# A change to a kernel

A Trainium2 kernel in raw Bass. Each change is traced through the code before it is run; then its result is given, and at the end why.

## The inputs

The reference program's inputs, by name, type and shape:

~~~text
x: float32 [2, 1024, 256]
ctx_768: float32 [2, 154, 192]
L0_attn_Wq: float32 [256, 256]
L0_attn_bq: float32 [256]
L0_attn_Wk: float32 [256, 256]
L0_attn_bk: float32 [256]
L0_attn_Wv: float32 [256, 256]
L0_attn_bv: float32 [256]
L0_attn_Wf: float32 [256, 256]
L0_attn_bf: float32 [256]
L0_xattn_Wq: float32 [256, 256]
L0_xattn_bq: float32 [256]
L0_xattn_Wk: float32 [192, 256]
L0_xattn_bk: float32 [256]
L0_xattn_Wv: float32 [192, 256]
L0_xattn_bv: float32 [256]
L0_xattn_Wo: float32 [256, 256]
L0_xattn_bo: float32 [256]
L0_ffn_router_w: float32 [256, 8]
L0_ffn_w1: float32 [8, 256, 704]
L0_ffn_v1: float32 [8, 256, 704]
L0_ffn_w2: float32 [8, 704, 256]
L0_ffn_bias: float32 [256]
L1_attn_W_qkv: float32 [256, 768]
L1_attn_b_qkv: float32 [768]
L1_attn_W_out: float32 [256, 256]
L1_attn_b_out: float32 [256]
L1_xattn_wq: float32 [256, 256]
L1_xattn_bq: float32 [256]
L1_xattn_wk: float32 [192, 256]
L1_xattn_bk: float32 [256]
L1_xattn_wv: float32 [192, 256]
L1_xattn_bv: float32 [256]
L1_xattn_wo: float32 [256, 256]
L1_xattn_bo: float32 [256]
L1_ffn_g1: float32 [256]
L1_ffn_Wq: float32 [256, 256]
L1_ffn_Wdkv: float32 [256, 128]
L1_ffn_Wuk: float32 [128, 256]
L1_ffn_Wuv: float32 [128, 256]
L1_ffn_Wo: float32 [256, 256]
L1_ffn_g2: float32 [256]
L1_ffn_gate_w: float32 [256, 8]
L1_ffn_w1: float32 [8, 256, 512]
L1_ffn_w2: float32 [8, 512, 256]
~~~

## The kernel

This version passes the check below. Parts that the changes do not touch are left out, as marked.

~~~python
from contextlib import ExitStack
import numpy as np
import concourse.bass as bass
from concourse import mybir
F32 = mybir.dt.float32
BF16 = mybir.dt.bfloat16
I32 = mybir.dt.int32
U32 = mybir.dt.uint32
ACT = mybir.ActivationFunctionType
ALU = mybir.AluOpType
AX = mybir.AxisListType
ds = bass.ds
P = 128
NB, S, D = 2, 1024, 256
# ... lines 15 to 33 left out
NPLACE = 4
def wait(eng, sem, value, start=0):
    if isinstance(value, int) and value <= 0:
        return
    eng.wait_ge(sem, start + value)
def hold(eng, sem, value, marker):
    eng.wait_ge(sem, value)
    eng.sem_inc(marker, 1)
def attention_steps(mode, keys):
    steps = []
    for qh in range(2):
        blocks = range(-(-keys // P))
        if mode == "bwd":
            blocks = [b for b in reversed(blocks) if b >= 4 * qh]
        elif mode in ("fwd", "causal"):
            blocks = [b for b in blocks if b < 4 * qh + 4]
        blocks = list(blocks)
        for kb in blocks:
            c0, c1, diag = 0, 512, None
            d = kb - 4 * qh
            if mode in ("fwd", "causal") and d >= 0:
                c0, diag = d * P, d * P
            if mode == "bwd" and d < 4:
# ... lines 57 to 77 stand in the diff
        for kind, left in kinds.items():
            if left:
                eng, us, lag, needs = tasks[kind, left[0]]
                needs = [x for x in needs if x in tasks]
                if all(x in end for x in needs):
                    start = max([free.get(eng, 0.0)] + [end[x] for x in needs])
                    ready.append((start, eng, (kind, left[0])))
        first = min(ready)
        near = [x for x in ready if x[1] == first[1] and x[0] <= first[0] + 0.1]
        start, eng, key = max(near, key=lambda x: tail_of(x[2]))
        _, us, lag, _ = tasks[key]
        free[eng] = start + us
        end[key] = start + us + lag
        order.setdefault(eng, []).append(key)
        kinds[key[0]].pop(0)
    return order, max(free.values())
class SelfAttention:
# ... lines 95 to 130 left out
    def plan(self):
        score = [sum(0.03 + max(0.05, w / 2400) + (0.06 if diag is not None else 0) for _ in range(HG))
# ... lines 133 to 244 left out
class CrossAttention:
    LEAD = 8.0
    def __init__(self, name, clip, q_scr, n):
# ... lines 248 to 252 left out
        kinds = ("F", "S") if clip else ("S",)
        self.parts = [(kind, n) for n in range(self.tiles) for kind in kinds]
# ... lines 255 to 363 left out
def build_decoder(nc, a, out):
    stack = ExitStack()
    with stack:
        words = 52900
        arena = stack.enter_context(nc.sbuf_tensor("arena", [P, words], F32))
# ... lines 369 to 371 left out
        def sem(name):
            if name not in sems:
                sems[name] = stack.enter_context(nc.semaphore(name))
            return sems[name]
        top = [0]
        def take(n):
            top[0] += n
            assert top[0] <= words, top[0]
            return arena[:, top[0] - n:top[0]]
        x_tok = take(NT * D).rearrange("p (t d) -> p t d", t=NT)
        ident = take(P)
        identb = take(P // 2).bitcast(BF16)
        mask_right = take(P // 2).bitcast(BF16)
        mask_left = take(P // 2).bitcast(BF16)
        lower = take(P // 2).bitcast(BF16)
        onesb = take(P // 2).bitcast(BF16)
# ... lines 388 to 393 stand in the diff
        tile_expert = take(NTILE).bitcast(I32)
        tile_no = take(NTILE)
        wslots = [take(2576) for _ in range(2)]
        tok_base = top[0]
        o_tok = take(NT * D)
        ats_base = top[0]
        ats = take(TPB * D).rearrange("p (t d) -> p t d", t=TPB)
        att = take(TPB * D).rearrange("p (t c q) -> p t c q", t=TPB, c=DC)
        w2_low = arena[:, tok_base:top[0]]
        r_tok = take(TPB * D).rearrange("p (t d) -> p t d", t=TPB)
        xts_flat = take(DC * S)
# ... lines 405 to 448 left out
        places = w2_high[:, 0:NPLACE * 768].bitcast(BF16).rearrange("p (s k t) -> p s k t", s=NPLACE, k=3)
        rest = arena[:, rest_base:rest_base + NPLACE * 512].rearrange("p (s t) -> p s t", s=NPLACE)
# ... lines 451 to 467 left out
        stage_done = sem("stage_done")
# ... lines 469 to 496 left out
        def load_weights(sp, n):
            if n < len(wdefs):
                for dst, src in wdefs[n]:
                    sp.dma_start(dst, src, allow_slow_non_contiguous=True).then_inc(sem(f"weights{n}"), 16)
        def weights_ready(eng, n):
            eng.wait_ge(sem(f"weights{n}"), 16 * len(wdefs[n]))
        def setup_pool(pool):
            c0 = sem("const_base")
# ... lines 505 to 509 left out
            nc.gpsimd.memset(eps_col, 1e-5)
# ... lines 511 to 531 left out
        def setup_sp(sp):
            load_weights(sp, 0)
        stages.append(("setup", {"pool": setup_pool, "sp": setup_sp}))
        def load_queries(sp, at, g):
            s, i = at.groups[g]
            row = 0
            for n, _ in PARTS:
                sp.dma_start(q_all[s][row:row + 16 * n, i].rearrange("r c h t -> r c (h t)"),
                             at.q_scr[s, i // NB, i % NB].rearrange("c (r h) t -> r c (h t)", h=HG)[0:16 * n])\
                    .then_inc(sem(f"att_ld{g}"), 16)
                row += 16 * n
        def load_group(sp, at, g):
            s, i = at.groups[g]
            q, k = stk[g % 3]
            done = sem(f"att_ld{g % 3}")
# ... lines 547 to 555 left out
                        .then_inc(done, 16)
                row += 16 * n
            if at.alibi:
                sp.dma_start(q[STK:STK + 6].rearrange("r c h t -> r c (h t)"), a["alibi_q"][s, i]).then_inc(done, 16)
                sp.dma_start(k[STK:STK + 6, :, :], a["alibi_k"][s, i]).then_inc(done, 16)
        def load_first(sp, at):
            if at.keys < S:
                load_queries(sp, at, 0)
            else:
                load_group(sp, at, 0)
        def token_stage(name, wn, source, norm, rms, outs, w, x_out=True, h_rows=None, final=False,
# ... lines 567 to 572 stand in the diff
            units = []
            for half in range(n_halves):
                for o in outs:
                    if o[0] in ("latent", "logits"):
                        units.append((o[0], o, None, half))
                    elif o[0] in ("qk", "klat"):
                        units += [(o[0], o, f, half) for f in range(2)]
                    elif o[0] in ("v", "vlat"):
                        units += [(o[0], o, None, p) for p in (2 * half, 2 * half + 1)]
            per = len(units) // n_halves
            qk_no = {}
# ... lines 584 to 586 left out
            nqk = len(qk_no)
            lats = {u: n for n, u in enumerate(u for u, x in enumerate(units) if x[0] == "latent")}
            n_work = 2 if has_in else 4
            def make_plan():
                tasks = {}
                def task(eng, kind, n, us, lag, *needs):
                    tasks[kind, n] = (eng, us, lag, needs)
                normed = "norm" if rms is None else "rms"
                for h in range(0 if has_in else n_halves):
                    task("SP", "xin", h, 0.5, 2.5)
                if context:
                    task("SP", "cload", 0, 4.0, 3.0, ("xin", n_halves - 1))
                for p in range(n_pairs if has_in else 0):
                    if source == "proj":
# ... lines 601 to 606 left out
                    task("DVE", "add", p, 0.75 if source == "proj" else 1.9, 0.15, ("prj", p), ("load", p),
                         (normed if not norm else "norm", p - 4), ("more", p - 4))
                    task("DVE", "moments", p, 1.25, 0.15, ("add", p), ("square", p - 4))
                    if norm:
                        if source == "proj":
# ... lines 612 to 614 left out
                        task("DVE", "norm", p, 0.85 if source == "proj" else 1.1, 0.15, ("spread", p), ("root", p))
                    if rms is not None:
# ... lines 617 to 625 left out
                    if between_sp:
# ... lines 627 to 629 left out
                for u, (kind, o, f, part) in enumerate(units):
# ... lines 631 to 634 left out
                    task("PE", "unit", u, {"klat": 0.9, "vlat": 0.9, "logits": 1.6}.get(kind, 1.75), 0.2, *needs)
# ... lines 636 to 638 left out
                    elif u in qk_no:
                        before = [v for v, n in qk_no.items() if n == qk_no[u] - NPLACE]
# ... lines 641 to 649 left out
                if context:
                    context.tasks(task)
                return list_order(tasks)
# ... lines 653 to 658 left out
            def tr_row(u):
                return x_tok[:, u, :] if rms is None else h_row(u)
            def stored(n):
                return 32 * (n // NPLACE)
            def half_end(half):
                return per * (half + 1)
            plan, plan_us = make_plan()
            def load_xt(sp, half):
                sp.dma_start(xts_all[:, :, 512 * half:512 * half + 512],
                             a["xT"][:, 512 * half:512 * half + 512].rearrange("(c p) t -> p c t", p=P))\
                    .then_inc(t(f"xt_in{half}"), 16)
            def store_unit(sp, u):
                kind, o, f, half = units[u]
                n = qk_no[u]
                sp.wait_ge(t("third"), n + 1)
                for j in range(2):
# ... lines 675 to 681 stand in the diff
                for k in range(2):
                    sp.dma_start(gathered[:, k, ring(p), :],
                                 y_rows[1 + k * T + 256 * p:1 + k * T + 256 * p + 256, :]
                                 .rearrange("(t p) d -> p t d", p=P)).then_inc(t(f"rows{p % 4}"), 16)
            def store_rows(sp, p):
                rows = x_tok if rms is None else h_rows
                sp.wait_ge(t("xs" if rms is None else "h"), 2 * p + 2)
                sp.dma_start(x_rows[256 * p:256 * p + 256, :].rearrange("(t p) d -> p t d", p=P), rows[:, tiles(p), :])\
                    .then_inc(sem(f"{name}_rows_out"), 16)
            def store_out(sp, p):
                sp.wait_ge(t("xs"), 2 * p + 2)
# ... lines 693 to 699 stand in the diff
                for kind, n in plan.get("SP", []):
                    if kind == "xin":
# ... lines 702 to 717 stand in the diff
                    elif kind == "cstore":
# ... lines 719 to 728 stand in the diff
                pool.wait_ge(t("second"), n + 1)
                nc.gpsimd.tensor_tensor(places[:, s, 2, :], rest[:, s, :], places[:, s, 1, :],
                                        ALU.subtract).then_inc(t("third"), 1)
            def pool_norm(pool, p):
                hold(pool, t("mv"), 2 * p + 2, t("held_pool"))
                nc.gpsimd.tensor_scalar(rstd[:, 0, ring(p)], mv[:, 0, ring(p), 1], 1e-5, None, ALU.add)\
                    .then_inc(t("pool_n"), 1)
                pool.wait_ge(t("pool_n"), 2 * p + 1)
                nc.gpsimd.tensor_tensor(rstd[:, 0, ring(p)], rstd[:, 0, ring(p)], halves[:, 0:2], ALU.pow)\
                    .then_inc(t("pool_n"), 1)
            def pool_rms(pool, p):
# ... lines 740 to 756 left out
            def pool_prog(pool):
                for kind, n in plan.get("POOL", []):
# ... lines 759 to 766 left out
                    elif kind == "cthird":
                        context.pool_third(pool, n)
# ... lines 769 to 776 left out
            def act_att(act, p):
                act.wait_ge(t("tra_ps"), p + 1)
                wait(act, t("prj_ps"), p - 3)
                nc.scalar.activation(att[:, ring(p), :, :].rearrange("p t c q -> p (t c q)"),
                                     bank[p % 2][:, :], ACT.Copy).then_inc(t("att"), 1)
            def act_root(act, p):
                act.wait_ge(t("mv"), 2 * p + 2)
                nc.scalar.activation(rstd[:, 0, ring(p)], mv[:, 0, ring(p), 1], ACT.Sqrt,
                                     bias=eps_col[:, 0:1]).then_inc(t("root"), 1)
            def act_xts(act, p):
                act.wait_ge(t("trx_ps"), p + 1)
                if p >= 4:
                    act.wait_ge(t("work_ps"), half_end(p // 2 - 2))
                at0 = 256 * (p % 4)
                nc.scalar.activation(xts[:, :, at0:at0 + 256].rearrange("p c (t q) -> p c t q", t=2),
                                     bank[4 + p % 2][:, :].rearrange("p (t c q) -> p t c q", t=2, c=DC)
                                     .rearrange("p t c q -> p c t q"), ACT.Copy).then_inc(t("xts"), 1)
            def act_first(act, u):
                kind, o, f, half = units[u]
# ... lines 796 to 802 stand in the diff
                else:
                    nc.scalar.activation(places[:, s, 0, :], work_bank(u)[:, :], ACT.Copy).then_inc(t("first"), 1)
            def act_second(act, u):
                n = qk_no[u]
                s = n % NPLACE
                act.wait_ge(t("rest_u"), n + 1)
                nc.scalar.activation(places[:, s, 1, :], rest[:, s, :], ACT.Copy).then_inc(t("second"), 1)
            def act_latent(act, u):
                half = units[u][3]
                act.wait_ge(t("work_ps"), u + 1)
                if half >= 2:
# ... lines 814 to 819 stand in the diff
                    if kind == "rows":
                        stage_rows(act, n)
                    elif kind == "att":
                        act_att(act, n)
                    elif kind == "root":
                        act_root(act, n)
                    elif kind == "xts":
                        act_xts(act, n)
                    elif kind == "latent":
                        act_latent(act, n)
                    elif kind == "first":
# ... lines 831 to 833 left out
                    elif kind == "cfirst":
                        context.act_first(act, n)
                    elif kind == "csecond":
                        context.act_second(act, n)
            def pe_tra(pe, p):
                pe.wait_ge(t("ats"), p + 1)
                wait(pe, t("att"), p - 1)
# ... lines 841 to 845 left out
            def pe_prj(pe, p):
                pe.wait_ge(t("att"), p + 1)
                wait(pe, t("r"), p - 1)
# ... lines 849 to 853 left out
            def pe_trx(pe, p):
                pe.wait_ge(t("xs" if rms is None else "h"), 2 * p + 2)
                wait(pe, t("xts"), p - 1)
# ... lines 857 to 863 left out
            def pe_unit(pe, u):
# ... lines 865 to 867 left out
                if u % per == 0:
                    if has_in:
# ... lines 870 to 872 left out
                wait(pe, t("work_free"), u + 1 - n_work)
                xt = xts[:, :, half % 2 * 512:half % 2 * 512 + 512] if has_in else \
# ... lines 875 to 900 left out
            def pe_prog(pe):
                weights_ready(pe, wn)
                for kind, n in plan.get("PE", []):
# ... lines 904 to 911 left out
                    elif kind == "ckey":
                        context.pe_keys(pe, n)
                    elif kind == "cvalue":
                        context.pe_values(pe, n)
            def dve_add(dve, p):
# ... lines 917 to 921 left out
                if source == "proj":
# ... lines 923 to 944 left out
            def dve_norm(dve, p):
                if source == "comb":
# ... lines 947 to 963 left out
            def dve_unit(dve, u):
                kind, o, f, half = units[u]
                ps = work_bank(u)
                if kind == "latent":
                    dve.wait_ge(t("lat"), lats[u] + 1)
                    dve.wait_ge(t("work_free"), u)
                    dve.sem_inc(t("work_free"), 1)
                elif kind in ("qk", "klat"):
                    n = qk_no[u]
                    s = n % NPLACE
                    dve.wait_ge(t("work_ps"), u + 1)
                    dve.wait_ge(t("first"), n + 1)
                    wait(dve, t("third"), n + 1 - NPLACE)
                    bias = o[2] if kind == "qk" else None
                    if bias is None:
                        nc.vector.tensor_tensor(rest[:, s, :], ps[:, :], places[:, s, 0, :], ALU.subtract)\
                            .then_inc(t("rest_u"), 1)
                    else:
                        nc.vector.scalar_tensor_tensor(out=rest[:, s, :], in0=ps[:, :], scalar=bias[:, f:f + 1],
                                                       in1=places[:, s, 0, :], op0=ALU.add, op1=ALU.subtract)\
                            .then_inc(t("rest_u"), 1)
                    dve.wait_ge(t("rest_u"), n + 1)
                    dve.sem_inc(t("work_free"), 1)
# ... lines 987 to 1002 left out
            def dve_prog(dve):
                if wn is not None:
                    weights_ready(dve, wn)
                for kind, n in plan.get("DVE", []):
# ... lines 1007 to 1014 left out
                        dve_norm(dve, n)
                    elif kind == "again":
                        dve_moments(dve, n, 1, [x_tok[:, u, :] for u in (2 * n, 2 * n + 1)], t("xs"), 2 * n + 2, "mv2")
                    elif kind == "rms":
                        dve_rms(dve, n)
                    elif kind == "evict":
                        dve_unit(dve, n)
                    elif kind == "cclear":
                        context.dve_clear(dve)
                    elif kind == "cbias":
                        context.dve_bias(dve, n)
                    elif kind == "crest":
# ... lines 1027 to 1033 stand in the diff
        def load_context_rows(sp):
            ct = ats.rearrange("p t d -> p (t d)")[:, 0:2 * NB * SC].rearrange("p (c t) -> p c t", c=2)
            for c, n in enumerate((P, CW - P)):
                sp.dma_start(ct[0:n, c, :], a["ctxT"][c * P:c * P + n, :]).then_inc(sem("ctx_in"), 16)
        class ContextPart:
            def __init__(self, wn):
                self.wn = wn
                self.ct = ats.rearrange("p t d -> p (t d)")[:, 0:2 * NB * SC].rearrange("p (c t) -> p c t", c=2)
                self.vx = o_tok.rearrange("p (l g b n w) -> p l g b n w", l=2, g=4, b=NB, n=2)
                self.rows = (P, CW - P)
                self.n_tok = NB * SC
                self.kunits = [(l, f) for l in range(2) for f in range(2)]
                self.vunits = [(l, b, kb) for l in range(2) for b in range(NB) for kb in range(2)]
            def t(self, n):
                return sem(f"ctx_{n}")
            def tasks(self, task):
# ... lines 1050 to 1061 left out
            def load(self, sp):
                load_context_rows(sp)
                load_weights(sp, self.wn)
                sp.dma_start(x_tok, a["x"].rearrange("b (t p) d -> p (b t) d", p=P)).then_inc(sem("x_loaded"), 16)
            def store(self, sp, n):
                t, (l, f) = self.t, self.kunits[n]
                sp.wait_ge(t("third"), n + 1)
                for j in range(2):
                    for b in range(NB):
                        sp.dma_start(kx_scr[l][f, :, j * NB + b, :].rearrange("(k r) t -> r k t", k=3),
                                     parts[j * 64:j * 64 + 64, n % 2, :, b * SC:b * SC + SC])\
                            .then_inc(t(f"scr{n % 2}"), 16)
            def store_values(self, sp):
                t = self.t
                sp.wait_ge(t("v"), len(self.vunits))
                sp.wait_ge(t("columns"), 1 + HG)
# ... lines 1078 to 1083 stand in the diff
            def pe_keys(self, pe, n):
                t, ct, (l, f) = self.t, self.ct, self.kunits[n]
                if n == 0:
                    weights_ready(pe, self.wn)
                    pe.wait_ge(t("in"), 32)
                wait(pe, t("u"), n - 1)
                for c in range(2):
                    last = nc.tensor.matmul(bank[n % 2][:, 0:self.n_tok],
                                            w_ctx[l]["wk"][0:self.rows[c], c, f * P:f * P + P],
                                            ct[0:self.rows[c], c, :], start=(c == 0), stop=(c == 1))
                last.then_inc(t("k_ps"), 1)
            def pe_values(self, pe, n):
                t, ct, (l, b, kb) = self.t, self.ct, self.vunits[n]
                wait(pe, t("v"), n - 1)
# ... lines 1098 to 1110 left out
            def act_first(self, act, n):
                t, s = self.t, n % 2
                act.wait_ge(t("u"), n + 1)
                wait(act, t(f"scr{s}"), (n // 2) * 64)
# ... lines 1115 to 1136 left out
            def dve_bias(self, dve, n):
                t, s, (l, f) = self.t, n % 2, self.kunits[n]
                if n == 0:
                    weights_ready(dve, self.wn)
                wait(dve, t("third"), n - 1)
# ... lines 1142 to 1149 left out
            def dve_values(self, dve, n):
# ... lines 1151 to 1153 left out
                if kb == 0:
                    for g in range(4):
                        last = nc.vector.tensor_tensor(
                            vx[:, l, g, b, 0, :].rearrange("p (h w) -> p h w", h=HG)[:, :, 0:HD],
                            bank[2 + n % 2][:, 64 * g:64 * g + 64].rearrange("p (h w) -> p h w", h=HG),
                            bv[:, g], ALU.add)
                else:
                    for h in range(HG):
                        r0, r1 = 32 * h, 32 * h + FEW
                        last = nc.vector.tensor_tensor(
                            vx[r0:r1, l, :, b, 1, r0:r0 + HD],
# ... lines 1165 to 1170 stand in the diff
            for p in range(0, NT, 4):
# ... lines 1172 to 1177 stand in the diff
            for s in range(2):
                row = 0
                for n_parts, part in PARTS:
                    for r in range(n_parts):
                        sp.dma_start(k_all[s][row:row + 16, :, :, 0:SC].rearrange("p h i t -> p (h i) t"),
                                     kx_scr[n][s].rearrange("(r h) i t -> r (h i) t", h=HG)
                                     [16 * part:16 * part + 16]).then_inc(done, 16)
                        row += 16
                sp.dma_start(k_all[s][STK:STK + 3, :, :, 0:SC].rearrange("p h i t -> p (h i) t"),
                             a["ones_x"].rearrange("p i (h t) -> p (i h) t", t=SC)).then_inc(done, 16)
        def context_loaded(eng, n):
            eng.wait_ge(sem(f"context{n}"), 16 * 15)
        def self_attention_stage(at, bias=None, extra_sp=None):
            def t(n):
                return sem(f"att_{n}")
# ... lines 1193 to 1208 left out
            def sp_prog(sp):
# ... lines 1210 to 1236 left out
            def pool_prog(pool):
# ... lines 1238 to 1243 left out
                for j in range(4):
                    pool_split(pool, j)
                    if j == 0 and bias:
                        add_bias(pool, *bias)
# ... lines 1248 to 1252 left out
            def pe_max(pe, j, n):
# ... lines 1254 to 1262 left out
                wait(pe, t("taken"), turn - 1)
                dst = region(turn)
                dcol = {"fwd": width - P, "causal": width - P, "bwd": 0}.get(mode)
                pitch = {4: max(P, width if width in (P, 2 * P) else P), 2: 512, 1: 1024}[len(heads)]
                for n_h, h in enumerate(heads):
                    base = n_h * pitch
                    for lo in range(0, width, 512):
                        hi = min(width, lo + 512)
                        masked = on_pe and dcol is not None and lo <= dcol < hi
# ... lines 1272 to 1277 left out
            def pe_scores(pe, k, n):
# ... lines 1279 to 1288 left out
                wait(pe, t("p"), no - 2)
                width = c1 - c0
                for n_h, h in enumerate(heads):
                    b = bank[st_bank[no % 3]]
                    at0 = n_h * width
                    last = nc.tensor.matmul(b[:, at0:at0 + width], kk[0:rows, h, kb * P:kb * P + P],
                                            q[0:rows, qh, h, c0:c1], start=True, stop=diag is None)
                    if diag is not None:
# ... lines 1297 to 1300 left out
            def pe_values(pe, k):
                j, kb, c0, c1, diag, first, end = at.steps[k]
                g, qh = at.jobs[j]
                if first:
                    if qh == 0:
                        pe.wait_ge(t("vs"), g + 1)
                    wait(pe, t("o_sb"), j)
# ... lines 1308 to 1316 left out
            def pe_move_out(pe, j):
                turn = at.turn["OT", j]
                pe.wait_ge(t("o_sb"), j + 1)
                wait(pe, t("taken"), turn - 1)
# ... lines 1321 to 1323 left out
            def pe_prog(pe):
# ... lines 1325 to 1336 left out
            def act_prog(act):
                for k, (j, kb, c0, c1, diag, first, end) in enumerate(at.steps):
                    wait(act, t("pv"), k - 3)
# ... lines 1340 to 1347 left out
            def dve_max(dve, j, n):
# ... lines 1349 to 1352 left out
                if at.adds(j, n):
# ... lines 1354 to 1357 left out
                    wait(dve, t("taken"), turn - 1)
# ... lines 1359 to 1375 left out
            def dve_move_max(dve, j):
                turn = at.turn["MT", j]
                dve.wait_ge(t("a_ps"), turn + 1)
                wait(dve, t("m_parts"), j - 1)
                nc.vector.tensor_scalar(m_f2[j % 2][0:32, :], region(turn)[0:32, 0:P], -1.0, None, ALU.mult)\
                    .then_inc(t("taken"), 1)
            def pool_split(pool, j):
                m, parts = m_f2[j % 2], m_parts2[j % 2]
                pool.wait_ge(t("taken"), at.turn["MT", j] + 1)
                wait(pool, t(f"mld{j % 2}"), 48 * (j // 2))
# ... lines 1386 to 1409 left out
            def dve_prog(dve):
# ... lines 1411 to 1421 left out
            stages.append((at.name, {"sp": sp_prog, "pool": pool_prog, "pe": pe_prog, "act": act_prog, "dve": dve_prog}))
        def cross_attention_stage(at, bias=None):
            def t(n):
                return sem(f"att_{n}")
# ... lines 1426 to 1435 left out
            def place(j, n):
# ... lines 1437 to 1444 left out
            def sp_prog(sp):
# ... lines 1446 to 1453 left out
            def pool_split(pool, j):
# ... lines 1455 to 1463 left out
                wait(pool, t(f"mld{j % 2}"), 48 * (j // 2))
# ... lines 1465 to 1473 left out
            def pool_prog(pool):
# ... lines 1475 to 1477 left out
                for j in range(len(at.jobs)):
                    pool_split(pool, j)
                    if j == 1 and bias:
                        add_bias(pool, *bias)
            def pe_max(pe, j, n):
# ... lines 1483 to 1487 left out
                wait(pe, t("taken"), turn - 1)
# ... lines 1489 to 1492 left out
            def pe_scores(pe, j, n):
# ... lines 1494 to 1501 left out
                wait(pe, t("p"), no - 2)
# ... lines 1503 to 1512 left out
            def pe_values(pe, j, tail):
                g, qh = at.jobs[j]
                s, i = at.groups[g]
                values = v_cross[:, 2 * s + i // NB, i % NB, tail, :]
                if not tail:
                    wait(pe, t("o_sb"), j)
                if at.clip:
                    pe.wait_ge(t("clip"), j * at.tiles + HG + tail)
                else:
                    pe.wait_ge(t("p"), at.part(j, "S", HG - 1 + tail) + 1)
                if tail:
                    last = nc.tensor.matmul(bank[o_bank][:, :], values, place(j, HG), start=False, stop=True)
                else:
                    for h in range(HG):
                        last = nc.tensor.matmul(bank[o_bank][32 * h:32 * h + 32, :], values[:, 32 * h:32 * h + 32],
                                                place(j, h), start=True, stop=False)
# ... lines 1529 to 1533 left out
            def pe_move_out(pe, j):
                turn = at.turn["OT", j]
                pe.wait_ge(t("o_sb"), j + 1)
                wait(pe, t("taken"), turn - 1)
# ... lines 1538 to 1540 left out
            def pe_prog(pe):
# ... lines 1542 to 1554 left out
            def act_exp(act, j, n):
# ... lines 1556 to 1559 left out
                if kind == "F":
                    no_f = j * at.tiles + tile
                    wait(act, t("clip"), no_f - nf + 1)
                    nc.scalar.activation(floors[no_f % nf], src, ACT.Exp, bias=minus_clamp[:, 0:1], scale=QSCALE)\
                        .then_inc(t("p"), 1)
                else:
                    if tile == 0:
                        wait(act, t("pv"), 2 * (j - 2))
                    nc.scalar.activation(place(j, tile), src, ACT.Exp, scale=QSCALE).then_inc(t("p"), 1)
            def act_prog(act):
# ... lines 1570 to 1581 left out
            def dve_move_max(dve, j):
                turn = at.turn["MT", j]
                dve.wait_ge(t("a_ps"), turn + 1)
                wait(dve, t("m_parts"), j - 1)
# ... lines 1586 to 1591 left out
            def dve_clip(dve, j, n):
                dve.wait_ge(t("p"), at.part(j, "S", n) + 1)
                nc.vector.scalar_tensor_tensor(out=place(j, n), in0=place(j, n), scalar=1.0,
# ... lines 1595 to 1608 left out
            def dve_prog(dve):
# ... lines 1610 to 1620 left out
            stages.append((at.name, {"sp": sp_prog, "pool": pool_prog, "pe": pe_prog, "act": act_prog, "dve": dve_prog}))
        scratch = arena[:, route_base:route_base + 20 * NT * NX]
        def routing_stage(name, soft_all, before, experts, extra_sp=None):
            def t(n):
                return sem(f"route_{n}")
# ... lines 1626 to 1658 left out
            def dve_prog(dve):
# ... lines 1660 to 1665 left out
                for src, m, oh in ((lg, m1, oh1), (lg2, m2, oh2)):
# ... lines 1667 to 1671 left out
                    if oh is oh1:
# ... lines 1673 to 1739 left out
            def pe_prog(pe):
# ... lines 1741 to 1751 left out
            def act_prog(act):
# ... lines 1753 to 1755 left out
            def pool_prog(pool):
                nc.gpsimd.iota(count_i, pattern=[[1, P]], base=0, channel_multiplier=0)
                nc.gpsimd.iota(kt_i, pattern=[[1, 2 * NT]], base=0, channel_multiplier=0)
                nc.gpsimd.iota(spare_i, pattern=[[P, NTILE]], base=1 + 2 * T, channel_multiplier=1)
                nc.gpsimd.iota(lane_i, pattern=[[1, 1]], base=1, channel_multiplier=1).then_inc(t("iota"), 1)
                pool.wait_ge(t("iota"), 1)
                nc.gpsimd.tensor_copy(count_b, count_i).then_inc(t("counts"), 1)
                nc.gpsimd.tensor_copy(kt_f, kt_i).then_inc(t("counts"), 1)
                nc.gpsimd.tensor_copy(spare, spare_i).then_inc(t("counts"), 1)
                nc.gpsimd.tensor_copy(lane_f, lane_i).then_inc(t("counts"), 1)
                pool.wait_ge(sem(f"{before}_rows_out"), 16 * NT // 2)
# ... lines 1767 to 1773 stand in the diff
        def fetch_rows(name, n):
            nc.gpsimd.indirect_dma_start(
                out=fetched[:, n % 2, :], out_offset=None, in_=x_rows,
                in_offset=bass.IndirectOffsetOnAxis(ap=row_ids[:, 0, n:n + 1].bitcast(U32), axis=0))\
                .then_inc(sem(f"{name}_in{n % 2}"), 16)
        def expert_stage(name, gated, F, wu, w2, weights_wait, bias=None, extra_sp=None):
            def t(n):
                return sem(f"experts_{n}")
            nf = (F + P - 1) // P
            fw = [min(P, F - n * P) for n in range(nf)]
            half = F // 2 if F > 512 else F
# ... lines 1785 to 1795 left out
            def t_in(s):
                return sem(f"{name}_in{s}")
            def t_out(s):
                return sem(f"{name}_out{s}")
# ... lines 1800 to 1804 left out
            def release(pool, n):
                pool.wait_ge(t_out(n % 2), 16 * (n // 2 + 1))
                pool.sem_inc(t(f"free{n % 2}"), 1)
            def pool_prog(pool):
                for s in range(2):
                    pool.sem_inc(t(f"free{s}"), 1)
                for n in range(NTILE):
                    if n >= 4:
                        release(pool, n - 4)
                    if n + 2 < NTILE:
                        pool.wait_ge(t("xT_ps"), n + 1)
                        fetch_rows(name, n + 2)
                    if n >= 2:
                        scatter(pool, n - 2)
                    if bias and n == 4:
                        add_bias(pool, *bias)
                release(pool, NTILE - 4)
# ... lines 1822 to 1827 stand in the diff
                for s in range(2):
                    sp.wait_ge(t_out(s), 16 * ((NTILE + 1 - s) // 2))
            def pe_xt(pe, n, s, n2):
                pe.wait_ge(t_in(s), 16 * (n2 + 1))
                wait(pe, t("xT"), n)
                for c in range(DC):
                    last = nc.tensor.transpose(bank[6][:, c * P:c * P + P], xin[:, s, c * P:c * P + P], ident)
                last.then_inc(t("xT_ps"), 1)
            def pe_up(pe, n, s):
                e = pe.value_load(tile_expert[0:1, ds(n, 1)], min_val=0, max_val=NX - 1)
                pe.wait_ge(t("xT"), n + 1)
                wait(pe, t("g" if gated else "h"), n)
                for w in range(2 if gated else 1):
                    if w == 1:
                        wait(pe, t("h"), n)
# ... lines 1843 to 1849 left out
            def pe_ht(pe, n):
                pe.wait_ge(t("h"), n + 1)
                wait(pe, t("hT"), n)
# ... lines 1853 to 1856 left out
            def pe_down(pe, n, s):
                e = pe.value_load(tile_expert[0:1, ds(n, 1)], min_val=0, max_val=NX - 1)
                pe.wait_ge(t("hT"), n + 1)
                wait(pe, t("y"), n, 1)
# ... lines 1861 to 1865 left out
            def pe_prog(pe):
                weights_wait(pe)
                pe.sem_inc(t("y_ps"), 1)
# ... lines 1869 to 1890 left out
            def act_xt(act, n, s):
                act.wait_ge(t("xT_ps"), n + 1)
                wait(act, t("up"), (n - 1) * up)
                nc.scalar.activation(xT[:, s, :, :].rearrange("p c q -> p (c q)"), bank[6][:, 0:D], ACT.Copy)\
                    .then_inc(t("xT"), 1)
            def act_hidden(act, n):
                act.wait_ge(t("up"), n * up + 1)
                if gated:
                    wait(act, t("h"), n)
# ... lines 1900 to 1902 left out
                else:
                    wait(act, t("hT_ps"), n)
                    nc.scalar.activation(hs, bank[0][:, 0:F], ACT.Silu).then_inc(t("h"), 1)
            def act_out(act, n, s, n2):
                act.wait_ge(t("y_ps"), 1 + n + 1)
                wait(act, t(f"free{s}"), n2, 1)
                nc.scalar.activation(yo[:, s, :], bank[7][:, 0:D], ACT.Copy).then_inc(t("y"), 1)
            def act_prog(act):
                act.sem_inc(t("y"), 1)
# ... lines 1912 to 1927 left out
            def dve_tile(dve, n, s):
                if gated:
                    dve.wait_ge(t("g"), n + 1)
                    dve.wait_ge(t("up"), n * up + 2)
                    wait(dve, t("hT_ps"), n)
# ... lines 1933 to 1936 left out
                dve.wait_ge(t("hT_ps"), n + 1)
                wait(dve, t("y_ps"), n - 1, 1)
                whole = F // P
                last = nc.vector.tensor_copy(hT[:, s, 0:whole, :].rearrange("p n q -> p (n q)"),
                                             psum[:, 2048:2048 + whole * P])
                if whole < nf:
                    last = nc.vector.tensor_copy(hT[0:fw[whole], s, whole, :],
                                                 psum[0:fw[whole], 2048 + whole * P:2048 + whole * P + P])
                last.then_inc(t("hT"), 1)
            def dve_prog(dve):
                dve_tile(dve, 0, 0)
# ... lines 1948 to 1954 stand in the diff
        v = weights(("mat", g("L0_attn_Wq")), ("mat", g("L0_attn_Wk")), ("mat", g("L0_attn_Wv")),
                    ("row", g("L0_attn_bv")), ("col", g("L0_attn_bq")), ("col", g("L0_attn_bk")))
        W["t0"] = dict(zip(("wq", "wk", "wv", "bv", "bq", "bk"), v))
        v = weights(("mat", g("L0_xattn_Wk")), ("mat", g("L0_xattn_Wv")), ("row", g("L0_xattn_bv")),
                    ("col", g("L0_xattn_bk")),
                    ("mat", g("L1_xattn_wk")), ("mat", g("L1_xattn_wv")), ("col", g("L1_xattn_bk")))
        w_ctx = [dict(zip(("wk", "wv", "bv", "bk"), v[0:4])), dict(zip(("wk", "wv", "bk"), v[4:7]))]
        bvx1 = floor_t.rearrange("p h q -> p (h q)")[:, 0:D]
        wdefs[-1].append((bvx1, g("L1_xattn_bv").partition_broadcast(P)))
        w_ctx[1]["bv"] = bvx1
        v = weights(("mat", g("L0_attn_Wf")), ("row", g("L0_attn_bf")), ("mat", g("L0_xattn_Wq")), ("col", g("L0_xattn_bq")))
# ... lines 1966 to 1989 left out
        def up_weights0(sp, first, end):
            for e in range(first, end):
                for w, src in enumerate((g("L0_ffn_w1"), g("L0_ffn_v1"))):
                    sp.dma_start(wu0[:, e, :, w, :], src[e].rearrange("(c p) f -> p c f", p=P)).then_inc(sem("up0"), 16)
            if end == NX:
                down_weights0(sp, (4, 5))
        def down_weights0(sp, chunks):
            for n in chunks:
                r = min(P, F0 - n * P)
                sp.dma_start(w2_0[n][0:r, :, :], g("L0_ffn_w2")[:, n * P:n * P + r, :].rearrange("e p d -> p e d"))\
                    .then_inc(sem("down0"), 16)
        def weights1(sp, e):
            sp.dma_start(wu1[:, e, :, 0, :], g("L1_ffn_w1")[e].rearrange("(c p) f -> p c f", p=P))\
                .then_inc(sem("up1"), 16)
            for n in range(4 if e == NX - 1 else 0):
                sp.dma_start(w2_1[n], g("L1_ffn_w2")[:, n * P:n * P + P, :].rearrange("e p d -> p e d"))\
                    .then_inc(sem("down1"), 16)
        def weights0_wait(pe):
            pe.wait_ge(sem("up0"), 16 * 2 * NX)
            pe.wait_ge(sem("down0"), 16 * 6)
        def weights1_wait(pe):
            pe.wait_ge(sem("up1"), 16 * NX)
            pe.wait_ge(sem("down1"), 16 * 4)
# ... lines 2013 to 2018 left out
        token_stage("t0", 0, "x", False, None,
                    [("qk", w["wq"], w["bq"], q_halves), ("qk", w["wk"], w["bk"], k_scr),
                     ("v", w["wv"], w["bv"])], w, following=at0, context=ContextPart(1))
        self_attention_stage(at0, (2, W["t1"]["brow"]), lambda sp: load_weights(sp, 2))
        w = W["t1"]
        token_stage("t1", 2, "proj", True, None, [("qk", w["wq"], w["bq"], q_halves)], w,
# ... lines 2025 to 2027 left out
        token_stage("t2", 3, "proj", True, None, [("logits", w["router"], logits)], w,
                    between_sp=lambda sp, p: up_weights0(sp, p, p + 1), next_weights=False)
        routing_stage("rt0", True, "t2", "ex0", lambda sp: down_weights0(sp, (0, 1, 2, 3)))
        expert_stage("ex0", True, F0, wu0, w2_0, weights0_wait, (4, W["t3"]["brow"]),
                     lambda sp: load_weights(sp, 4))
        w = W["t3"]
        token_stage("t3", 4, "comb", True, None,
# ... lines 2035 to 2038 left out
        token_stage("t4", 5, "proj", True, None, [("qk", w["wq"], w["bq"], q_halves)], w,
# ... lines 2040 to 2042 left out
        token_stage("t5", 6, "proj", True, w["g1"],
# ... lines 2044 to 2047 left out
        token_stage("t6", 7, "proj", False, w["g2"], [("logits", w["router"], logits)], w, x_out="add",
                    h_rows=v_tok.rearrange("p (t d) -> p t d", t=NT), between_sp=weights1)
        routing_stage("rt1", False, "t6", "ex1")
        expert_stage("ex1", False, F1, wu1, w2_1, weights1_wait)
        token_stage("t7", None, "comb", True, None, [], {}, x_out=False, final=True)
        family = {"t": "tok_", "c": "ctx_", "a": "att_", "x": "att_", "m": "att_", "r": "route_", "e": "experts_"}
        def run(eng, key):
            for n, (name, progs) in enumerate(stages):
                if n:
                    eng.wait_ge(stage_done, 5 * n)
                    if key == "pool":
                        kind = family.get(stages[n - 1][0][0])
                        for other, handle in sems.items():
                            if kind and other.startswith(kind):
                                eng.sem_clear(handle)
# ... lines 2063 to 2069 stand in the diff
            run(sp, "sp")
        @block.tensor
        def _(pe):
            run(pe, "pe")
        @block.scalar
        def _(act):
            run(act, "act")
        @block.vector
        def _(dve):
            run(dve, "dve")
        @block.gpsimd
# ... lines 2081 to 2130 left out
~~~

## The check

Each version is built for the chip and then run in the instruction-level simulator with its race detector on. The run must end, and the outputs must be finite and agree with the reference within bounds. A version can fail by a data race, a semaphore race, a deadlock, NaN or inf, wrong values, a read of memory that it has not written, or a refusal by the build. The simulator fills memory that was never written with NaN and refuses most reads of bytes that still belong to an earlier tile. The race detector takes semaphore waits and drains, with what follows from them, as order. Queue order serves between TensorE's matmuls and transposes, except in the row-tile case below; on another engine it does not order a compute instruction's write after an earlier compute instruction's read, whatever the distance. It also counts as data races, when nothing orders them, two engines on one PSUM bank and 32-partition quadrant, reads included; two matmuls from different row tiles of one tiling mode into one bank and quadrant; and two Pool instructions in which different Q7 cores both read or both write the same 16 partitions, the cores being counted from each operand's start partition. A wait on an engine's compute instruction covers its earlier compute instructions. Most reads of SBUF or PSUM bytes last written under another tensor's name are refused, padding included.

## Change 1, to the kernel above

~~~diff
--- before.py
+++ after.py
@@ -57,21 +57,24 @@
                 c1, diag = (d + 1) * P, d * P
             steps.append((qh, kb, min(kb * P, keys - P), c0, c1, diag, kb == blocks[0], kb == blocks[-1]))
     return steps
+def lag_of(tasks, key):
+    return tasks[key][2]
 def list_order(tasks):
     tail = {}
     def tail_of(key):
         if key not in tail:
-            tail[key] = 0.0
-            tail[key] = tasks[key][1] + tasks[key][2] + max([tail_of(x) for x in users[key]], default=0.0)
+            tail[key] = tasks[key][1] + max([lag + tail_of(x) for x, lag in users[key]], default=tasks[key][2])
         return tail[key]
     users = {key: [] for key in tasks}
+    kinds = {}
     for key, (eng, us, lag, needs) in tasks.items():
         for x in needs:
             if x in tasks:
-                users[x].append(key)
-    kinds = {}
-    for kind, n in tasks:
-        kinds.setdefault(kind, []).append(n)
+                users[x].append((key, lag_of(tasks, x)))
+        same = kinds.setdefault(key[0], [])
+        if same:
+            users[key[0], same[-1]].append((key, 0.0))
+        same.append(key[1])
     free, end, order = {}, {}, {}
     while any(kinds.values()):
         ready = []
@@ -388,6 +391,7 @@
         pick_max = take(P // 2).bitcast(BF16)
         minus_clamp = take(1)
         eps_col = take(1)
+        idle_col = take(1)
         halves = take(16)
         expert_rank = take(NT * NX).rearrange("p (t e) -> p t e", t=NT)
         gate_w = take(2 * NT).rearrange("p (k t) -> p k t", k=2)
@@ -567,6 +571,8 @@
                         early_sp=None, following=None, between_sp=None, next_weights=True, context=None):
             def t(n):
                 return sem(f"tok_{n}")
+            def out_sem(place):
+                return sem(f"{name}_out{place}")
             wo = w.get("wo")
             has_in = source != "x"
             n_pairs, n_halves = NT // 2, NT // 4
@@ -675,7 +681,7 @@
                     dst = o[-1][f, j, half // 2]
                     rows = dst[half % 2] if len(dst.shape) == 3 else dst[:, half % 2 * 512:half % 2 * 512 + 512]
                     sp.dma_start(rows.rearrange("(k r) t -> r k t", k=3),
-                                 places[j * 64:j * 64 + 64, n % NPLACE, :, :]).then_inc(t(f"scr{n % NPLACE}"), 16)
+                                 places[j * 64:j * 64 + 64, n % NPLACE, :, :]).then_inc(out_sem(n % NPLACE), 16)
             def load_rows(sp, p):
                 if p >= 4:
                     sp.wait_ge(t("r"), p - 3)
@@ -693,7 +699,7 @@
                 sp.dma_start(out[p // 4, p % 4 * 256:p % 4 * 256 + 256, :].rearrange("(t p) d -> p t d", p=P),
                              x_tok[:, tiles(p), :]).then_inc(t("out"), 16)
             def sp_prog(sp):
-                if wn is not None and has_in and next_weights:
+                if wn is not None and source == "proj" and next_weights:
                     load_weights(sp, wn + 1)
                 if early_sp:
                     early_sp(sp)
@@ -702,16 +708,19 @@
                         load_xt(sp, n)
                     elif kind == "load":
                         load_rows(sp, n)
+                        if n == 3 and wn is not None and next_weights:
+                            load_weights(sp, wn + 1)
                     elif kind == "keep":
-                        between_sp(sp, n)
                         store_rows(sp, n)
+                        if n + 1 < n_pairs:
+                            between_sp(sp, n)
                     elif kind == "final":
                         store_out(sp, n)
                     elif kind == "store":
                         store_unit(sp, n)
                     elif kind == "ahead":
                         for place in range(NPLACE):
-                            wait(sp, t(f"scr{place}"), stored(nqk // 2))
+                            wait(sp, out_sem(place), stored(nqk // 2))
                         load_first(sp, following)
                     elif kind == "cload":
                         context.load(sp)
@@ -719,10 +728,15 @@
                         context.store(sp, n)
                 if final:
                     sp.wait_ge(t("out"), 16 * n_pairs)
-                for place in range(NPLACE if nqk else 0):
-                    sp.wait_ge(t(f"scr{place}"), stored(nqk))
                 if context:
                     context.store_values(sp)
+            def sp_stored(sp):
+                for place in range(NPLACE if nqk else 0):
+                    sp.wait_ge(out_sem(place), stored(nqk))
+                if context:
+                    context.stored(sp)
+                if between_sp:
+                    between_sp(sp, n_pairs - 1)
             def pool_third(pool, u):
                 n = qk_no[u]
                 s = n % NPLACE
@@ -796,7 +810,7 @@
                 n = qk_no[u]
                 s = n % NPLACE
                 act.wait_ge(t("work_ps"), u + 1)
-                wait(act, t(f"scr{s}"), stored(n))
+                wait(act, out_sem(s), stored(n))
                 if kind == "qk" and o[2] is not None:
                     nc.scalar.activation(places[:, s, 0, :], work_bank(u)[:, :], ACT.Identity,
                                          bias=o[2][:, f:f + 1]).then_inc(t("first"), 1)
@@ -814,6 +828,8 @@
                     act.wait_ge(t("work_ps"), half_end(half - 2))
                 nc.scalar.activation(lat[:, half % 2, :], work_bank(u)[:, :], ACT.Copy).then_inc(t("lat"), 1)
             def act_prog(act):
+                if source == "comb":
+                    nc.scalar.activation(idle_col, eps_col[:, 0:1], ACT.Sqrt).then_inc(t("table"), 1)
                 if wn is not None:
                     weights_ready(act, wn)
                 for kind, n in plan.get("ACT", []):
@@ -1027,7 +1043,7 @@
                         context.dve_rest(dve, n)
                     elif kind == "cmove":
                         context.dve_values(dve, n)
-            progs = {"sp": sp_prog, "dve": dve_prog, "pool": pool_prog, "act": act_prog}
+            progs = {"sp": sp_prog, "dve": dve_prog, "pool": pool_prog, "act": act_prog, "sp_behind": sp_stored}
             if units or source == "proj":
                 progs["pe"] = pe_prog
             stages.append((name, progs))
@@ -1078,6 +1094,8 @@
                 for l in range(2):
                     sp.dma_start(vx_scr[l], self.vx[:, l].rearrange("p g b n w -> p (g b n w)"))\
                         .then_inc(t("vstored"), 16)
+            def stored(self, sp):
+                t = self.t
                 sp.wait_ge(t("vstored"), 16 * 2)
                 for s in range(2):
                     sp.wait_ge(t(f"scr{s}"), 16 * 4 * 2)
@@ -1165,6 +1183,7 @@
                             bank[2 + n % 2][r0:r1, 0:64].rearrange("p (g w) -> p g w", g=4),
                             bv[r0:r1, :, h], ALU.add)
                 last.then_inc(t("v"), 1)
+        biased = [0]
         def add_bias(pool, n, row):
             weights_ready(pool, n)
             pool.wait_ge(sem("x_loaded"), 16)
@@ -1172,6 +1191,7 @@
                 nc.gpsimd.tensor_tensor(x_tok[:, p:p + 4, :], x_tok[:, p:p + 4, :],
                                         row.unsqueeze(1).to_broadcast([P, 4, D]), ALU.add)\
                     .then_inc(sem("bias_added"), 1)
+                biased[0] += 1
         def load_context(sp, n):
             done = sem(f"context{n}")
             sp.dma_start(v_cross.rearrange("p g b n w -> p (g b n w)"), vx_scr[n]).then_inc(done, 16)
@@ -1767,7 +1787,7 @@
                 pool.wait_ge(t("x_id"), 1)
                 fetch_rows(experts, 0)
                 fetch_rows(experts, 1)
-            progs = {"dve": dve_prog, "pe": pe_prog, "act": act_prog, "pool": pool_prog}
+            progs = {"dve": dve_prog, "pe": pe_prog, "act": act_prog, "pool": pool_prog, "undrained": "pool"}
             if extra_sp:
                 progs["sp"] = extra_sp
             stages.append((name, progs))
@@ -1822,6 +1842,8 @@
                 scatter(pool, NTILE - 2)
                 release(pool, NTILE - 3)
                 scatter(pool, NTILE - 1)
+                if bias:
+                    pool.wait_ge(sem("bias_added"), biased[0])
             def sp_prog(sp):
                 if extra_sp:
                     extra_sp(sp)
@@ -1948,7 +1970,8 @@
                 with dve.Fori(0, (NTILE - 1) // 2) as i:
                     dve_tile(dve, 2 * i + 1, 1)
                     dve_tile(dve, 2 * i + 2, 0)
-            progs = {"sp": sp_prog, "pool": pool_prog, "pe": pe_prog, "act": act_prog, "dve": dve_prog}
+            progs = {"sp": sp_prog, "pool": pool_prog, "pe": pe_prog, "act": act_prog, "dve": dve_prog,
+                     "undrained": "pool"}
             stages.append((name, progs))
         g = a.get
         W = {}
@@ -2063,7 +2086,12 @@
                 if key in progs:
                     progs[key](eng)
                 if n + 1 < len(stages):
-                    eng.drain().then_inc(stage_done, 1)
+                    if key == progs.get("undrained"):
+                        eng.sem_inc(stage_done, 1)
+                    else:
+                        eng.drain().then_inc(stage_done, 1)
+                if f"{key}_behind" in progs:
+                    progs[f"{key}_behind"](eng)
         block = stack.enter_context(nc.Block())
         @block.sync
         def _(sp):
~~~

### Trace

1. Hunks in order.
- `list_order`: tail weights change, and a zero-lag same-kind chain is added. Every token stage's engine order may change.
- `idle_col = take(1)`: one arena word, shifting later buffers.
- `out_sem`: `tok_scr{place}` becomes `{name}_out{place}` in `store_unit`, the "ahead" wait and `act_first`.
- `sp_prog`: "comb" stages load the next weights after load 3. "keep" stores rows first, then calls `between_sp`, except for the last pair.
- `sp_stored` (`sp_behind`): out waits, `context.stored` and the last `between_sp` run behind the SP stage increment.
- `act_prog`: an early Sqrt into `idle_col`, incrementing `tok_table`.
- `biased`: a build-time count, with a final `bias_added` wait in the expert Pool program.
- Routing and expert stages: Pool signals by `sem_inc` instead of a drain.

2. Does the new `list_order` build? `users` is filled for all keys before the loop. `users[key[0], same[-1]]` is the earlier key of that kind, so it exists. The entries are `(key, lag)` pairs, and `tail_of` unpacks `for x, lag`. The old guard `tail[key] = 0.0` against cycles is gone. A cycle of needs plus same-kind successors would have left `ready` empty in the passing scheduler too, which pops each kind in insertion order. The graph is therefore acyclic and the recursion ends.

3. Can the new order deadlock? A task is placed only when its needs have an `end`, so each engine's order is a prefix of one common topological order. Within a kind the order stays 0, 1, 2..., so counts such as `wait_ge(t("work_ps"), u + 1)` keep their meaning. A fault needs a run-time wait missing from the needs. The printed add task lists `("prj", p)`, `("norm", p - 4)` and `("more", p - 4)`, which matches ring reuse. The needs at 601-649 are partly left out and cannot settle more.

4. `idle_col`: `take(1)` returns `arena[:, a:a+1]`, a [128,1] fp32 operand. `eps_col` was set by Pool in setup, before stage_done. ACT reads and writes SBUF legally, and `activation` without bias already appears in `act_exp`. It runs in t3 and t7, and the two writes are separated by ACT's own drains and stage waits. `tok_table` has no waiter. Its t3 increment precedes ACT's drain, and Pool clears `tok_` only after `stage_done` 5n. Word offsets keep bf16 views 4-byte aligned. The arena total cannot be formed; growth is 4 bytes.

5. Semaphore names. Token stages clear names starting `tok_`, and `t0_out0` does not match, so SP waiting on it after signalling cannot lose its value. Each stage has its own name, so no old counts leak in. Expert names are `ex0_out0`, which are distinct. For t0, two qk outputs × 2 f × 4 halves give 16 units and 4 per place, so `stored(16)` = 128. Each unit posts 2 DMAs × 16 = 32, and 4 × 32 = 128. "ahead" waits for `stored(8)` = 64. `act_first` with n=5 waits for `t0_out1` ≥ 32, the sum from n=1 alone, since store 5 needs `third` ≥ 6, which follows that `first`. The counts agree.

6. `context.stored` waits on `ctx_vstored` ≥ 32 and `ctx_scr{s}` ≥ 128. Could Pool clear these meanwhile? t0 maps to `tok_`; `ctx_` belongs only to a stage starting with "c", and context work is now part of t0. 2 kunits per slot × 2 × 2 DMAs × 16 = 128, as waited for. `t = self.t` is defined again in the new method.

7. Do later SP loads overtake the stores in DRAM? SP order is drain, increment, `sp_stored`, then the next program. Its loads of `q_scr`, `kx_scr` and `vx_scr` are issued after full counts are seen. That is the completion-semaphore wait the Trainium skill's page on DMA bandwidth and descriptors asks for between dependent DMAs. Closed.

8. What about the SBUF sources still being read? After the early signal, store DMAs may still read `places` (in `w2_high`), `parts` and, for t0, `o_tok`, while the other engines enter attention. SP had already preloaded group 0 by "ahead" during the token stage, so PE and DVE can begin the maximum. DVE writes `m_f2`, and Pool writes `m_parts2` in `pool_split`. The `mld` waits at `48 * (j // 2)` show DMAs carrying the maximum parts; such a load issued by SP would fall behind `sp_stored`, holding back scores and exponentials. `add_bias(pool, 2, ...)` needs weights 2, loaded by SP later still, and writes `x_tok`, not a store source. The addresses of `m_f2`, `m_parts2` and `parts` and the start of the attention programs are left out. No printed line shows an overlap, but this is the most exposed place.

9. Moved `between_sp`. n_pairs = 8, so calls 0..6 follow `store_rows` and call 7 follows the signal. For t2, call 7 loads expert 7, then chunks 4 and 5. `up0` totals 16·2·8 = 256, and `down0` gets 2 + 4 chunks against 16·6 = 96. For t6, `weights1` with e=7 adds four `down1` DMAs, waited at 64. Neither name is cleared. Every load is issued later than before, so it meets no earlier reader. `t2_rows_out` still gets 8·16 = 128, awaited as `16 * NT // 2` = 128. Only t2 and t6 print a `between_sp`.

10. Weights in "comb". For t3, load p=3 has no `r` wait, since only p ≥ 4 has one, so weights 5 are always reached. The guard changed to `source == "proj"`. A "load" task in a proj stage would double the count, but `load_rows` fetches `gathered` from `y_rows`, the comb source, and the add task treats "prj" and "load" as alternatives. t7 has `wn` None. Closed as far as printed.

11. Pool undrained in routing. The engine work is four iotas and four copies. `wait_ge(t("iota"), 1)` covers the iotas. The copies increment `route_counts` up to 4; their consumers (left out) must wait before building row ids, and `pool.wait_ge(t("x_id"), 1)` then orders Pool behind DVE. The two fetches complete on `ex0_in0` and `ex0_in1`, which PE awaits and no clear touches. A sequencer increment may overtake engine work, as the Trainium skill's PSUM page warns of a trailing nop, so closure depends on `counts` being fully awaited. That wait is unseen, though the data needs all four tables.

12. Pool undrained in the expert stage. Its compute is `add_bias` only. Each call makes NT/4 = 4 increments and adds 4 to `biased[0]`. Pool programs are traced in stage order, in Python loops at these calls, so at ex0's end `biased[0]` is exactly every increment so far. `bias_added` is never cleared. The wait orders the x_tok writes before `sem_inc(stage_done, 1)`. ex1 has no bias. Fetches are awaited by PE at `t_in`, and scatters by SP at `16 * ((NTILE + 1 - s) // 2)`. `experts_free{s}`: one start increment plus releases 0..NTILE-3; ACT's last tile needs release NTILE-3, so all are consumed before ACT's drain and Pool's later clear.

13. `stage_done`: each engine still adds one per stage and nobody enters stage n+1 before 5(n+1), so no foreign increment can meet a wait. Only a key equal to `"pool"` matches `progs.get("undrained")`.

14. Forecast: each removed drain or wait has a visible replacement in count and name. The riskiest new access is the next stage's early writes against store DMAs still reading `places` and `parts`. SP waiting on `out_sem(place)` before its next loads closes most of it. The remainder would be a data race through left-out addresses. Second is the unseen `counts` wait. A pass is the likelier result.

Verdict before the run: it passes the check (chance of passing: 76 in 100).

### Result

The version passed the check.

## Why change 1 passed

A near version failed with a data race:

~~~text
RaceCondition: Single-core race (core 0)
READ(arena) without proper synchronization with prior op WRITE(arena) which is Pool instruction #276, but this READ is only synchronized with Pool instructions through #265.
Prior Instruction I-21844 :  PL TensorTensor wait:S[x_loaded]>=16 out=[dt.float32@arena_set:[[52900, 128], [1, 1024]]] in=[dt.float32@arena_set:[[52900, 128], [1, 1024]], dt.float32@arena_set+6661:[[52900, 128], [0, 4], [1, 256]]] op=AluOpType.add  update:S[bias_added]++1
[cut]
~~~

From that version to this one:

~~~diff
--- before.py
+++ after.py
@@ -1184,4 +1184,5 @@
                             bv[r0:r1, :, h], ALU.add)
                 last.then_inc(t("v"), 1)
+        biased = [0]
         def add_bias(pool, n, row):
             weights_ready(pool, n)
@@ -1191,4 +1192,5 @@
                                         row.unsqueeze(1).to_broadcast([P, 4, D]), ALU.add)\
                     .then_inc(sem("bias_added"), 1)
+                biased[0] += 1
         def load_context(sp, n):
             done = sem(f"context{n}")
@@ -1841,4 +1843,6 @@
                 release(pool, NTILE - 3)
                 scatter(pool, NTILE - 1)
+                if bias:
+                    pool.wait_ge(sem("bias_added"), biased[0])
             def sp_prog(sp):
                 if extra_sp:
~~~

The easiest place to break is the end of `ex0`. There `"undrained": "pool"` replaces Pool's `eng.drain().then_inc(stage_done, 1)` with `eng.sem_inc(stage_done, 1)`. That increment alone says nothing about Pool's compute instructions still in flight. At `n == 4` this stage calls `add_bias`, which rewrites `x_tok` in four Pool adds. The increments on `bias_added` had no waiter at the stage end once the drain was gone.

This version adds `pool.wait_ge(sem("bias_added"), biased[0])` before the Pool program ends. `biased[0] += 1` runs once per emitted add, and `bias_added` is not cleared by the printed families, so the wait covers every add so far. `stage_done` then follows them.

The near version differs only in those lines. Its message names a Pool TensorTensor at arena offset 0 with `S[bias_added]++1`, an `x_tok` add of 4 × 256 = 1024 words. A later READ was synchronized only through Pool #265, while the write is #276. The reader is cut; it is likely in the stage after `ex0`. In the passing kernel the drain protected the add. The deciding rule is the check's, that waits and drains make order. The PSUM skill page agrees: a sequencer increment alone is no completion signal.

The trace in hindsight. The forecast was right. Step 12 decided it: `biased[0]` equals all increments so far, four per call, and the wait precedes `sem_inc(stage_done, 1)`.

Step 3 is false in "a prefix of one common topological order": each engine's order is a subsequence of it. Step 14 is false in "each removed drain or wait has a visible replacement": step 11 itself found the wait on `counts`, for Pool's four copies in the routing stage, left out. Step 14 also ranked the store DMAs as the riskiest access; the near run points to the bias adds.

Steps 3, 8 and 11 rested partly on left-out lines, and step 9 takes NX as 8 from the eight calls. The pass settles those doubts for the simulator only; the chip was not run.

To carry over. When an engine's drain before a stage signal becomes a bare `sem_inc`, list that engine's reads and writes in the stage, those of the DMAs it issues included, and find, for each, a completion wait or an explicit drain before the signal or before the next access that conflicts with it.
